# A change to a kernel

A Trainium2 kernel in raw Bass. Each change is traced through the code before it is run; then its result is given, and at the end why.

## The kernel

This version passes the check below. Parts that the changes do not touch are left out, as marked.

~~~python
# ... lines 1 to 5 stand in the diff
F32R = mybir.dt.float32r
ALU = mybir.AluOpType
ACT = mybir.ActivationFunctionType
AX = mybir.AxisListType
P = 128
EPS = 1e-5
NB, SEQ, D = 4, 512, 256
KD = D // P
NT = NB * SEQ // P
TPB = SEQ // P
NH, HN = 16, 16
SLOT = 32
HPG = P // HN
STACK = 3 * HN
# ... lines 20 to 29 stand in the diff
        return ctx.enter_context(nc.sbuf_tensor(f"ln_{name}_{tag}", shape, F32))
    stats = sb("stats", [P, tiles, 6])
    mean_var = sb("mean_var", [P, tiles, 2])
    var_eps = sb("var_eps", [P, tiles])
# ... lines 34 to 36 left out
    stats_done, aggregated, half_set, eps_added, rstd_ready, normed, transposed, hi_done, lo_done = (
        semaphore(f"ln_{s}_{tag}") for s in ("stats_done", "aggregated", "half_set", "eps_added", "rstd_ready",
                                             "normed", "transposed", "hi_done", "lo_done"))
    def statistics(dve, g):
        for n in range(g * group, (g + 1) * group):
            dve.bn_stats(stats[:, n, :], x_tok[:, n, :]).then_inc(stats_done, 1)
# ... lines 43 to 45 left out
    def constants(pool):
        pool.memset(minus_half[:], -0.5).then_inc(half_set, 1)
        pool.wait_ge(half_set, 1)
    def deviations(pool, g):
        c = slice(g * group, (g + 1) * group)
        pool.wait_ge(aggregated, (g + 1) * group)
        pool.tensor_scalar(var_eps[:, c], mean_var[:, c, 1], EPS, None, ALU.add).then_inc(eps_added, 1)
        pool.wait_ge(eps_added, g + 1)
        pool.tensor_tensor(rstd[:, c], var_eps[:, c], minus_half[:], ALU.pow).then_inc(rstd_ready, 1)
    def normalise(dve, g):
# ... lines 56 to 58 left out
        for t in range(group):
            n = g * group + t
            dve.tensor_scalar(xn[:, g % 2, t, :], x_tok[:, n, :], mean_var[:, n, 0:1], rstd[:, n:n + 1],
                              ALU.subtract, ALU.mult).then_inc(normed, 1)
    def transpose(pe, g):
        pe.wait_ge(normed, (g + 1) * group)
        if g >= turns:
            pe.wait_ge(lo_done, KD * (g - turns + 1))
# ... lines 67 to 71 left out
    def high_parts(act, g):
        act.wait_ge(transposed, g + 1)
        for k in range(KD):
            act.activation(xn_hi[:, k, g * cols:(g + 1) * cols], xt[g % turns][k][:], ACT.Copy).then_inc(hi_done, 1)
    def low_parts(dve, g):
        for k in range(KD):
            dve.wait_ge(hi_done, g * KD + k + 1)
# ... lines 79 to 86 stand in the diff
        xt = [[ctx.enter_context(nc.psum_tensor(f"ln_xt{i}{k}_a", [P, SEQ], F32)) for k in range(KD)]
              for i in range(2)]
        ln = layer_norm(nc, ctx, semaphore, "a", x_tok, ident, xn_hi, xn_lo, xt, NT, TPB)
        x_loaded = [semaphore(f"x_loaded{b}") for b in range(NB)]
        w_loaded, ident_zero, ident_ready, set_up, w_hi_ready, w_lo_ready = (semaphore(n) for n in (
            "w_loaded", "ident_zero", "ident_ready", "set_up", "w_hi_ready", "w_lo_ready"))
        block = ctx.enter_context(nc.Block())
        @block.sync
        def _(sp):
# ... lines 96 to 98 left out
            for dst, src in loads:
                sp.dma_start(dst, src).then_inc(w_loaded, 16)
            sp.wait_ge(w_loaded, 16 * len(loads))
        @block.gpsimd
        def _(pool):
            pool.memset(ident[:], 0.0).then_inc(ident_zero, 1)
# ... lines 105 to 117 left out
        def _(dve):
# ... lines 119 to 127 left out
            dve.wait_ge(w_hi_ready, 1)
            dve.tensor_tensor(w_lo[:], w_raw, f32(w_hi[:]), ALU.subtract).then_inc(w_lo_ready, 1)
# ... lines 130 to 136 left out
        def _(act):
            for g in range(NB):
                ln.high_parts(act, g)
                if g == 1:
                    act.wait_ge(w_loaded, 16 * len(loads))
                    act.activation(w_hi[:], w_raw, ACT.Copy).then_inc(w_hi_ready, 1)
def softmax_attention(nc, semaphore, w_hi, w_lo, k_stack, v_tok, bias_rows, x_tok, xn_hi, xn_lo, ident, ctx_tok):
# ... lines 144 to 149 left out
    with ExitStack() as ctx:
        def sb(name, shape, dt=F32):
            return ctx.enter_context(nc.sbuf_tensor(name, shape, dt))
        def psum(name, shape):
            return ctx.enter_context(nc.psum_tensor(name, shape, F32))
        def sem(name):
            return semaphore(name)
# ... lines 157 to 170 left out
        bias_added = sem("a_bias_added")
        proj_done = sem("a_proj_done")
        dense_hi_done = sem("a_dense_hi_done")
        dense_lo_done = sem("a_dense_lo_done")
        stacked = [[sem(f"a_stacked{i}{q}") for q in range(quads)] for i in range(2)]
        v_done = sem("a_v_done")
        v_copied = sem("a_v_copied")
        scores_done = sem("a_scores_done")
        max_done = sem("a_max_done")
        max_t_done = sem("a_max_t_done")
        max_hi_done = sem("a_max_hi_done")
        max_lo_done = sem("a_max_lo_done")
        max_rows = [sem(f"a_max_rows{q}") for q in range(quads)]
        scores_t_done = sem("a_scores_t_done")
        probs_done = sem("a_probs_done")
        pv_done = sem("a_pv_done")
        ctx_copied = sem("a_ctx_copied")
        ctx_t_done = sem("a_ctx_t_done")
        rden_done = sem("a_rden_done")
        ctx_done = sem("a_ctx_done")
        block = ctx.enter_context(nc.Block())
        @block.sync
        def _(sp):
            def stack(g, quad):
                i, hs = g % 2, slice(quad * 4, quad * 4 + 4)
                rows = slice(quad * 4 * HN, (quad + 1) * 4 * HN)
                sp.wait_ge(dense_hi_done, 2 * g + 2)
                sp.wait_ge(dense_lo_done, 2 * g + 2)
                if g >= 2:
                    sp.wait_ge(scores_t_done, 2 * ((g - 2) * chunks + (quad + 1) * TPB))
                for dst, w, parts in ((q_stack[i], 0, (dense_hi, dense_lo, dense_hi)),
                                      (k_stack[i], 1, (dense_hi, dense_hi, dense_lo))):
                    for r, src in enumerate(parts):
                        sp.dma_start(f32(dst[r * HN:(r + 1) * HN, hs, :]),
                                     f32(src[rows, i, w, :])).then_inc(stacked[i][quad], 16)
            def rows(g, quad):
                i, hs = g % 2, slice(quad * 4, quad * 4 + 4)
                for r, src, done in ((STACK, max_hi, max_hi_done), (STACK + 1, max_lo, max_lo_done)):
                    sp.wait_ge(done, quads * g + quad + 1)
                    sp.dma_start(f32(q_stack[i][r:r + 1, hs, :]), f32(src[:, quad, :])).then_inc(max_rows[quad], 16)
# ... lines 211 to 222 left out
        def _(pool):
            pool.tensor_tensor(x_tok[:], x_tok[:], bias_rows[:].unsqueeze(1).to_broadcast([P, NT, D]),
                               ALU.add).then_inc(bias_added, 1)
        @block.tensor
        def _(pe):
# ... lines 228 to 247 left out
            def transpose_max(g, quad):
                pe.wait_ge(max_done, g * tiles_per_group + (quad + 1) * tiles_per_quad)
                js = slice(quad * tiles_per_quad, (quad + 1) * tiles_per_quad)
                pe.transpose(misc[0:tiles_per_quad, 0:P], neg_max[:, g % 2, js], ident[:]).then_inc(max_t_done, 1)
# ... lines 252 to 404 left out
        def _(dve):
# ... lines 406 to 422 left out
            def normalise(q):
# ... lines 424 to 448 left out
def project_context(nc, semaphore, w, ctx_tok, ident, x_tok):
    with ExitStack() as ctx:
# ... lines 451 to 454 left out
        turned_done, copied_act, copied_dve, acc_done, added = (
            semaphore(s) for s in ("p_turned_done", "p_copied_act", "p_copied_dve", "p_acc_done", "p_added"))
# ... lines 457 to 485 left out
        def _(act):
            for b in range(NB):
                act.wait_ge(turned_done, b + 1)
                if b >= 2:
                    act.wait_ge(acc_done, 2 * (b - 1))
                act.activation(ctx_t[:, b % 2, 0, :], turned[b % 2][0][:], ACT.Copy).then_inc(copied_act, 1)
        @block.vector
        def _(dve):
            def copy(b):
                dve.wait_ge(turned_done, b + 1)
# ... lines 496 to 499 left out
            for b in range(NB):
                if b + 1 < NB:
                    copy(b + 1)
                for half in range(2):
# ... lines 504 to 506 left out
                    dve.tensor_tensor(x_tok[:, t:t + 2, :], acc[n % 4][:], x_tok[:, t:t + 2, :],
                                      ALU.add).then_inc(added, 1)
def norm_and_ffn(nc, semaphore, tag, weights, xn_hi, xn_lo, ident, x_tok, ahead=None):
    w_in_raw, w_in_hi, w_in_lo, w3, w2 = weights
    with ExitStack() as ctx:
        def sb(name, shape, dt=F32):
            return ctx.enter_context(nc.sbuf_tensor(f"f_{name}_{tag}", shape, dt))
        def psum(name, shape):
            return ctx.enter_context(nc.psum_tensor(f"f_{name}_{tag}", shape, F32))
        def sem(name):
            return semaphore(f"f_{name}_{tag}")
# ... lines 518 to 522 left out
        masked = sb("masked", [P, NT, NE])
# ... lines 524 to 542 left out
        ln = layer_norm(nc, ctx, semaphore, tag, x_tok, ident, xn_hi, xn_lo, xt, NT, TPB)
# ... lines 544 to 546 left out
        (rank_set, w_hi_ready, w_lo_ready, router_done, router_read, logits_done, route,
         gap_ready, ratio_ready, gates_ready, up_done, up_read, mid_done, mid_read, acc_done,
         summed_ready, tail_done, tail_read, rows_done, rows_added) = (sem(n) for n in names)
# ... lines 550 to 564 left out
        def _(pe):
            def router(g):
                tok, j = slice(g * SEQ, (g + 1) * SEQ), 0
                pe.wait_ge(ln.lo_done, KD * (g + 1))
# ... lines 569 to 603 left out
            pe.wait_ge(w_hi_ready, 1)
            pe.wait_ge(w_lo_ready, 1)
# ... lines 606 to 636 left out
        def _(act):
            act.activation(w_in_hi[:], w_in_raw[:], ACT.Copy).then_inc(w_hi_ready, 1)
            ln.high_parts(act, 0)
            def copy_logits(g):
# ... lines 641 to 643 left out
                act.activation(logit_rows[:, g % 2, :], rows[:], ACT.Copy).then_inc(router_read, 1)
# ... lines 645 to 663 left out
        def _(dve):
            dve.wait_ge(w_hi_ready, 1)
            dve.tensor_tensor(w_in_lo[:], w_in_raw[:], f32(w_in_hi[:]), ALU.subtract).then_inc(w_lo_ready, 1)
# ... lines 667 to 678 left out
            step = 1
            wide = [P, NT, NE]
            for pick in range(2):
                src = logits if pick == 0 else masked
                dve.wait_ge(route, step)
                dve.tensor_reduce(top[:, pick, :], src[:], AX.X, ALU.max).then_inc(route, 1)
                dve.wait_ge(route, step + 1)
                dve.tensor_tensor(same[:], src[:], top[:, pick, :].unsqueeze(2).to_broadcast(wide),
                                  ALU.is_equal).then_inc(route, 1)
                dve.wait_ge(route, step + 2)
                dve.tensor_tensor(ranked[:], same[:], rank[:].unsqueeze(1).to_broadcast(wide),
                                  ALU.mult).then_inc(route, 1)
                dve.wait_ge(route, step + 3)
                dve.tensor_reduce(first[:, pick, :], ranked[:], AX.X, ALU.max).then_inc(route, 1)
                dve.wait_ge(route, step + 4)
# ... lines 694 to 696 left out
                if pick == 0:
                    dve.wait_ge(route, step)
                    dve.scalar_tensor_tensor(masked[:], chosen[:, 0, :, :], -3.0e38, logits[:],
                                             ALU.mult, ALU.add).then_inc(route, 1)
                    step += 1
            dve.wait_ge(route, step)
            dve.tensor_tensor(gap[:], top[:, 1, :], top[:, 0, :], ALU.subtract).then_inc(gap_ready, 1)
            dve.wait_ge(ratio_ready, 1)
            dve.tensor_scalar(total[:], ratio[:], 1.0, None, ALU.add).then_inc(route, 1)
            dve.wait_ge(route, step + 1)
            dve.reciprocal(weight[:, 0, :], total[:]).then_inc(route, 1)
            dve.wait_ge(route, step + 2)
            dve.tensor_tensor(weight[:, 1, :], ratio[:], weight[:, 0, :], ALU.mult).then_inc(route, 1)
            dve.wait_ge(route, step + 3)
            for pick in range(2):
                dve.tensor_tensor(gates[:, pick, :, :], chosen[:, pick, :, :],
                                  weight[:, pick, :].unsqueeze(2).to_broadcast(wide), ALU.mult).then_inc(route, 1)
            dve.wait_ge(route, step + 5)
            dve.tensor_tensor(gates[:, 2, :, :], gates[:, 0, :, :], gates[:, 1, :, :], ALU.add).then_inc(gates_ready, 1)
# ... lines 716 to 720 left out
            dve.tensor_tensor(x_tok[0:NE, 0, :], rows[:, 0:D], x_tok[0:NE, 0, :], ALU.add).then_inc(rows_added, 1)
def norm_and_decay(nc, semaphore, w_beta, bias, xn_hi, xn_lo, ident, x_tok, beta_tok, keep_rows):
    with ExitStack() as ctx:
        def sb(name, shape, dt=F32):
            return ctx.enter_context(nc.sbuf_tensor(f"d_{name}", shape, dt))
        def sem(name):
            return semaphore(f"d_{name}")
# ... lines 728 to 740 stand in the diff
        @block.sync
        def _(sp):
            for i, b in enumerate(order):
                sp.wait_ge(keep_done, i + 1)
                sp.dma_start(keep_rows[:, b, :], keep[:, b, :]).then_inc(written, 16)
# ... lines 746 to 751 stand in the diff
        def _(pe):
            def turn(i):
                pe.wait_ge(beta_done, i + 1)
                b = order[i]
                for t in range(TPB):
                    last = pe.transpose(turned[:, b * TPB + t, :], beta_rows[:, b, t * P:(t + 1) * P],
                                        ident[0:LH, 0:LH])
                last.then_inc(turned_done, 1)
            pe.wait_ge(w_hi_ready, 1)
            pe.wait_ge(w_lo_ready, 1)
            for i, b in enumerate(order):
                if b == 0:
                    pe.wait_ge(ln.lo_done, KD)
# ... lines 765 to 769 left out
                last.then_inc(z_done, 1)
# ... lines 771 to 776 left out
        def _(act):
            act.activation(w_hi[:], w_beta[:], ACT.Copy).then_inc(w_hi_ready, 1)
            for i, b in enumerate(order):
                act.wait_ge(z_done, i + 1)
                act.activation(beta_rows[:, b, :], z[b][:], ACT.Sigmoid, bias=bias[:]).then_inc(beta_done, 1)
                if i == 0:
                    ln.high_parts(act, 0)
        @block.vector
        def _(dve):
            dve.wait_ge(w_hi_ready, 1)
            dve.tensor_tensor(w_lo[:], w_beta[:], f32(w_hi[:]), ALU.subtract).then_inc(w_lo_ready, 1)
            ln.statistics(dve, 0)
            ln.normalise(dve, 0)
# ... lines 790 to 796 stand in the diff
    pool.tensor_scalar(w_hi[:, :, part, :], w_raw[:, :, part, :], 1.0, 0.0, ALU.mult, ALU.add).then_inc(hi_done, 1)
    pool.wait_ge(hi_done, count)
    pool.tensor_tensor(w_lo[:, :, part, :], w_raw[:, :, part, :], f32(w_hi[:, :, part, :]),
                       ALU.subtract).then_inc(ready, 1)
def first_head_weights(semaphore, w_raw, w_hi, w_lo, w_heads, others):
    loaded, constants_loaded, hi_done, ready = (semaphore(n) for n in (
        "first_loaded", "first_constants_loaded", "first_hi_done", "first_ready"))
    def load(sp):
        sp.dma_start(w_raw[:], w_heads[0]).then_inc(loaded, 16)
        for dst, src in others:
            sp.dma_start(dst, src).then_inc(constants_loaded, 16)
        sp.wait_ge(constants_loaded, 16 * len(others))
    def split(pool):
        pool.wait_ge(loaded, 16)
# ... lines 811 to 824 stand in the diff
        def psum(name, shape=(P, SEQ)):
            return ctx.enter_context(nc.psum_tensor(f"l_{name}", list(shape), F32))
        def sem(name):
            return semaphore(f"l_{name}")
        Q, K, G, V = range(4)
        w_raw, w_hi, w_lo = head_weights
# ... lines 831 to 837 stand in the diff
        scale = sb("scale", [P, 2, 2 * TPB])
# ... lines 839 to 844 stand in the diff
        values = sb("values", [P, 4, TPB, PAIR])
        gated = sb("gated", [P, 4, SEQ])
        proj_q, proj_k, proj_gv, turn_q, turn_k, score_a, score_b, outp = (psum(n) for n in (
            "proj_q", "proj_k", "proj_gv", "turn_q", "turn_k", "score_a", "score_b", "outp"))
        proj = (proj_q, proj_k)
        turn = (turn_q, turn_k)
        w_loaded, consts_set, w_hi_done, w_ready = (sem(n) for n in (
            "w_loaded", "consts_set", "w_hi_done", "w_ready"))
        keep_loaded = [sem(f"keep_loaded{i}") for i in range(4)]
        q_proj, k_proj, g_proj, v_proj = (sem(n) for n in ("q_proj", "k_proj", "g_proj", "v_proj"))
        q_tap, k_tap, q_step, k_step, q_conv, k_conv = (sem(n) for n in (
            "q_tap", "k_tap", "q_step", "k_step", "q_conv", "k_conv"))
        q_act, k_act, gate_act = (sem(n) for n in ("q_act", "k_act", "gate_act"))
# ... lines 858 to 865 stand in the diff
            (q_proj, k_proj), (q_tap, k_tap), (q_step, k_step), (q_conv, k_conv), (q_act, k_act))
        block = ctx.enter_context(nc.Block())
        def wait(eng, semaphore, count):
            if not isinstance(count, int) or count > 0:
                eng.wait_ge(semaphore, count)
# ... lines 871 to 876 stand in the diff
            for k in range(BODY):
                step(0, k, k)
            with eng.Fori(1, PAIRS) as pair:
                for k in range(BODY):
                    step(pair, k, pair * BODY + k)
            for k in range(lags):
                step(PAIRS, k, UNITS + k)
        @block.sync
# ... lines 885 to 893 stand in the diff
                    if not (isinstance(nxt, int) and nxt >= PAIRS):
                        sp.dma_start(w_raw[:], w_heads[bass.ds(nxt, 1)]).then_inc(w_loaded, 16)
            for k in range(BODY):
                step(0, k, k)
            with sp.Fori(1, PAIRS - 1) as pair:
                for k in range(BODY):
                    step(pair, k, pair * BODY + k)
# ... lines 901 to 903 left out
        def _(pool):
# ... lines 905 to 907 left out
            pool.tensor_copy(diag[:, 0:P], ident[:]).then_inc(consts_set, 1)
            def split_weights(pair, part):
                if part == Q:
                    wait(pool, w_loaded, 16 * pair)
                wait_apart(pool, (q_proj, k_proj, g_proj, v_proj)[part], BODY * pair)
                split_head_weights(pool, w_raw, w_hi, w_lo, part, w_hi_done, 4 * (pair - 1) + part + 1, w_ready)
            def scales(v, k, w):
# ... lines 915 to 917 left out
                wait(pool, norm_done[w], v - 1)
                pool.tensor_tensor(small[:, 1, tiles], st[:, :, 1], st[:, :, 4], ALU.subtract)
                pool.tensor_tensor(small[:, 2, tiles], st[:, :, 2], st[:, :, 5], ALU.add).then_inc(stat_step[w], 1)
# ... lines 921 to 923 left out
                pool.tensor_scalar(small[:, 4, tiles], small[:, 2, tiles], 1.0 / DK, EPS, ALU.mult,
                                   ALU.add).then_inc(stat_step[w], 1)
                wait(pool, stat_step[w], 4 * v + 2)
                pool.tensor_tensor(small[:, 6, tiles], small[:, 3, tiles], quarter[:, tiles],
                                   ALU.mult).then_inc(stat_step[w], 1)
                pool.tensor_scalar(small[:, 5, tiles], small[:, 0, tiles], -0.5, 0.0, ALU.mult, ALU.add)
                wait(pool, stat_step[w], 4 * v + 3)
                pool.tensor_tensor(small[:, 7, tiles], small[:, 6, tiles], small[:, 4, tiles],
                                   ALU.add).then_inc(stat_step[w], 1)
                wait(pool, stat_step[w], 4 * v + 4)
                pool.tensor_tensor(scale[:, i, tiles], small[:, 7, tiles], minus_half[:, tiles],
                                   ALU.pow).then_inc(scales_ready[w], 1)
# ... lines 936 to 946 stand in the diff
                    nxt = pair + 1
                    for part in (Q, K, G):
                        split_weights(nxt, part)
            for k in range(BODY):
                step(0, k, k)
            with pool.Fori(1, PAIRS - 1) as pair:
                for k in range(BODY):
                    step(pair, k, pair * BODY + k)
            for k in range(BODY):
# ... lines 956 to 965 stand in the diff
                b, e = k // 2, k % 2
                tok, ch, j = slice(b * SEQ, (b + 1) * SEQ), slice(e * DK, (e + 1) * DK), 0
                for kd in range(KD):
                    for lhs, rhs in split_passes(w_hi[:, kd, part, ch], w_lo[:, kd, part, ch],
                                                 xn_hi[:, kd, tok], xn_lo[:, kd, tok]):
# ... lines 971 to 973 left out
            def project_values(k):
                b, half = k // 2, k % 2
                for t in range(2):
                    n = b * TPB + half * 2 + t
                    tok, j = slice(n * P, (n + 1) * P), 0
                    for kd in range(KD):
                        for lhs, rhs in split_passes(xn_hi[:, kd, tok], xn_lo[:, kd, tok],
                                                     w_hi[:, kd, V, :], w_lo[:, kd, V, :]):
                            last = pe.matmul(proj_gv[:, t * PAIR:(t + 1) * PAIR], lhs, rhs,
                                             start=(j == 0), stop=(j == 3 * KD - 1))
                            j += 1
# ... lines 985 to 991 stand in the diff
                for t in range(TPB):
                    last = pe.transpose(turn[w][:, t * P:(t + 1) * P], conv[:, w, k % 2, t * P:(t + 1) * P], ident[:])
                last.then_inc(turned[w], 1)
            def turn_back(v, w):
                wait(pe, norm_done[w], v + 1)
                for t in range(TPB):
                    last = pe.transpose(turn[w][:, t * P:(t + 1) * P], normed[:, w, t, :], ident[:])
                last.then_inc(returned[w], 1)
            def step(pair, k, u):
                if has(u, 1):
                    for w in range(2):
                        turn_tokens(u - 1, (k - 1) % BODY, w)
                if has(u, 2):
# ... lines 1005 to 1024 stand in the diff
                    wait(pe, values_done, u)
                    project(proj_gv, G, k).then_inc(g_proj, 1)
                if has(u, 1):
                    turn_back(u - 1, 0)
# ... lines 1029 to 1049 stand in the diff
                    wait(pe, gated_done, min(v + 2, UNITS) if isinstance(v, int) else v + 2)
                    wait(pe, added, v)
                    head = 2 * (pair if k >= 4 else pair - 1)
                    for t in range(2):
                        for e in range(2):
                            tok = slice((half * 2 + t) * P, (half * 2 + t + 1) * P)
                            last = pe.matmul(outp[:, t * D:(t + 1) * D], gated[:, (2 * w + e) % 4, tok],
# ... lines 1057 to 1062 left out
        def _(act):
            def tap(pair, k, u, w):
# ... lines 1065 to 1067 left out
                act.activation(conv[:, w, m, :], proj[w][:], ACT.Copy,
                               scale=par[:, h, (w + 1) * TAPS - 1:(w + 1) * TAPS]).then_inc(tap_sem[w], 1)
            def silu(pair, k, u, w):
                h, m = 2 * pair + k % 2, k % 2
                wait_apart(act, conv_sem[w], u + 1)
                act.activation(conv[:, w, m, :], conv[:, w, m, :], ACT.Silu,
                               bias=par[:, h, 2 * TAPS + w:2 * TAPS + w + 1]).then_inc(act_sem[w], 1)
            def normalise(v, k, w):
# ... lines 1076 to 1081 stand in the diff
                                          scale=scale[:, m, j:j + 1], bias=shift[:, m, j:j + 1])
                last.then_inc(norm_done[w], 1)
# ... lines 1084 to 1090 stand in the diff
                before = (u - 1, (k - 1) % BODY)
                if has(u, 0):
# ... lines 1093 to 1098 stand in the diff
                    normalise(*before, 1)
                if has(u, 0):
                    wait(act, g_proj, u + 1)
# ... lines 1102 to 1104 left out
                if has(u, 1):
                    norm_affine(*before, 0)
                if has(u, 0):
# ... lines 1108 to 1114 stand in the diff
                h, m = 2 * pair + k % 2, k % 2
                if s == 1:
                    wait(dve, tap_sem[w], u + 1)
# ... lines 1118 to 1120 left out
                ins = dve.scalar_tensor_tensor(conv[:, w, m, s:], proj[w][:, 0:SEQ - s], par[:, h, tap:tap + 1],
                                               conv[:, w, m, s:], ALU.mult, ALU.add)
                ins.then_inc(conv_sem[w] if s == TAPS - 1 else step_sem[w], 1)
            def mask(score, v, k, at, n):
# ... lines 1125 to 1131 stand in the diff
                if has(u, 1):
                    v, m = u - 1, (k - 1) % 2
                    for w in range(2):
# ... lines 1135 to 1139 left out
                if has(u, 2):
                    v = u - 2
                    wait(dve, decay_done, v + 1)
                    wait(dve, read_out, v - 1)
# ... lines 1144 to 1166 stand in the diff
                if has(u, 3):
                    v, r = u - 3, (k - 3) % 4
                    wait(dve, read_out, v + 1)
                    wait(dve, gate_act, v + 1)
                    wait(dve, out_done, v - 2 - (k - 3) % 2)
                    dve.tensor_tensor(gated[:, r, :], outp[:], gate[:, r, :], ALU.mult).then_inc(gated_done, 1)
                if has(u, 1):
                    scan((k - 1) % 4, [1, 2, 3]).then_inc(decay_done, 1)
                if has(u, 0):
# ... lines 1176 to 1178 left out
                    wait(dve, read_out, u - half - 6)
                    dve.tensor_tensor(
# ... lines 1181 to 1183 left out
                        ALU.mult).then_inc(values_done, 1)
                if has(u, 4):
                    v, kk = u - 4, (k - 4) % BODY
# ... lines 1187 to 1189 left out
                    dve.tensor_tensor(x_tok[:, n:n + 2, :], outp[:].rearrange("p (t d) -> p t d", t=2),
                                      x_tok[:, n:n + 2, :], ALU.add).then_inc(added, 1)
            dve.wait_ge(consts_set, 4)
            steps(dve, step, 5)
def store(nc, semaphore, x_tok, out):
    with ExitStack() as ctx:
        stored = semaphore("stored")
        block = ctx.enter_context(nc.Block())
        @block.sync
# ... lines 1199 to 1206 stand in the diff
        return held[-1]
    with ExitStack() as ctx:
        def sb(name, shape, dt=F32, scope=ctx):
            return scope.enter_context(nc.sbuf_tensor(name, shape, dt))
        x_tok = sb("x_tok", [P, NT, D])
        ident = sb("ident", [P, P])
        xn_hi = sb("xn_hi", [P, KD, NB * SEQ], F32R)
        xn_lo = sb("xn_lo", [P, KD, NB * SEQ], F32R)
# ... lines 1215 to 1219 left out
        with ExitStack() as first:
# ... lines 1221 to 1223 left out
            with ExitStack() as attn:
# ... lines 1225 to 1229 left out
                loads = ((raw, w_qkv), (proj_w[:], w_proj), (bias_rows[:], b_proj.to_broadcast([P, D])),
                         (ffn[0][:], w_in), (ffn[3][:], w_mid), (ffn[4][:], w_out), (beta_w[:], w_beta),
                         (beta_bias[:], b_beta))
                load_and_norm(nc, semaphore, loads, x, ident, x_tok, xn_hi, xn_lo, qkv, k_stack, v_tok)
                softmax_attention(nc, semaphore, qkv[1], qkv[2], k_stack, v_tok, bias_rows, x_tok, xn_hi, xn_lo,
                                  ident, ctx_tok)
            project_context(nc, semaphore, proj_w, ctx_tok, ident, x_tok)
        with ExitStack() as second:
            head_weights = (sb("head_raw", [P, KD, 4, 2 * DK], scope=second),
# ... lines 1239 to 1255 stand in the diff
def kernel(**inputs):
    import numpy as np
    import concourse.bacc as bacc
    from concourse.bass_utils import run_bass_kernel_spmd
    def by_channel(a):
        return np.ascontiguousarray(a.reshape(-1, P, a.shape[-1]).transpose(1, 0, 2))
# ... lines 1262 to 1268 left out
    arrays = {
# ... lines 1270 to 1274 left out
        "w_mid": by_channel(a["L0_ffn_w3"].T),
        "w_out": by_channel(a["L0_ffn_w2"].T),
        "w_beta": by_channel(a["L0_attn_b_Wb"]),
        "b_beta": a["L0_attn_b_bb"][:, None],
        "w_heads": heads.transpose(2, 1, 0, 3, 4),
        "w_o": by_channel(a["L0_attn_b_Wo"]),
# ... lines 1281 to 1286 stand in the diff
            for n, v in arrays.items()}
    out = nc.dram_tensor("out", (NB, SEQ, D), F32, kind="ExternalOutput").ap()
    build(nc, out=out, **args)
    return run_bass_kernel_spmd(nc, [arrays], core_ids=[0]).results[0]["out"]
~~~

## The check

Each version is built for the chip and then run in the instruction-level simulator with its race detector on. The run must end, and the outputs must be finite and agree with the reference within bounds. A version can fail by a data race, a semaphore race, a deadlock, NaN or inf, wrong values, a read of memory that it has not written, or a refusal by the build. The simulator fills memory that was never written with NaN and refuses most reads of bytes that still belong to an earlier tile. The race detector takes semaphore waits and drains, with what follows from them, as order. Queue order serves between TensorE's matmuls and transposes, except in the row-tile case below; on another engine it does not order a compute instruction's write after an earlier compute instruction's read, whatever the distance. It also counts as data races, when nothing orders them, two engines on one PSUM bank and 32-partition quadrant, reads included; two matmuls from different row tiles of one tiling mode into one bank and quadrant; and two Pool instructions in which different Q7 cores both read or both write the same 16 partitions, the cores being counted from each operand's start partition. A wait on an engine's compute instruction covers its earlier compute instructions. Most reads of SBUF or PSUM bytes last written under another tensor's name are refused, padding included.

## Change 1, to the kernel above

~~~diff
--- before.py
+++ after.py
@@ -1,5 +1,4 @@
 from contextlib import ExitStack
-from types import SimpleNamespace
 import concourse.bass as bass
 from concourse import mybir
 F32 = mybir.dt.float32
@@ -20,10 +19,13 @@
 SOFT_SCALE = float(HN) ** -0.5
 NE = 8
 LH, DK, TAPS = 16, 128, 4
+HALF = SEQ // 2
 def f32(ap):
     return ap.bitcast(F32)
 def split_passes(hi_a, lo_a, hi_b, lo_b):
     return ((hi_a, hi_b), (hi_a, lo_b), (lo_a, hi_b))
+class Steps:
+    pass
 def layer_norm(nc, ctx, semaphore, tag, x_tok, ident, xn_hi, xn_lo, xt, tiles, group):
     cols, turns = group * P, len(xt)
     def sb(name, shape):
@@ -79,8 +81,10 @@
             c = slice(g * cols, (g + 1) * cols)
             dve.tensor_tensor(xn_lo[:, k, c], xt[g % turns][k][:], f32(xn_hi[:, k, c]),
                               ALU.subtract).then_inc(lo_done, 1)
-    return SimpleNamespace(statistics=statistics, constants=constants, deviations=deviations, normalise=normalise,
-                           transpose=transpose, high_parts=high_parts, low_parts=low_parts, lo_done=lo_done)
+    steps = Steps()
+    steps.statistics, steps.normalise, steps.low_parts, steps.lo_done = statistics, normalise, low_parts, lo_done
+    steps.constants, steps.deviations, steps.transpose, steps.high_parts = constants, deviations, transpose, high_parts
+    return steps
 def load_and_norm(nc, semaphore, loads, x, ident, x_tok, xn_hi, xn_lo, qkv, k_stack, v_tok):
     w_raw, w_hi, w_lo = qkv
     with ExitStack() as ctx:
@@ -728,13 +732,14 @@
         w_hi = sb("w_hi", [P, KD, LH], F32R)
         w_lo = sb("w_lo", [P, KD, LH], F32R)
         beta_rows = sb("beta_rows", [LH, NB, SEQ])
-        keep = sb("keep", [LH, NB, SEQ])
+        keep = sb("keep", [LH, NB, SEQ + HALF])
+        zeros = sb("zeros", [LH, HALF])
         z = [ctx.enter_context(nc.psum_tensor(f"d_z{b}", [LH, SEQ], F32)) for b in range(NB)]
         turned = ctx.enter_context(nc.psum_tensor("d_turned", [P, NT, LH], F32))
         xt = [[ctx.enter_context(nc.psum_tensor(f"d_xt{k}", [P, P], F32)) for k in range(KD)]]
         ln = layer_norm(nc, ctx, semaphore, "c", x_tok, ident, xn_hi, xn_lo, xt, 1, 1)
-        w_hi_ready, w_lo_ready, z_done, beta_done, keep_done, turned_done, copied, written = (
-            sem(n) for n in ("w_hi_ready", "w_lo_ready", "z_done", "beta_done", "keep_done", "turned_done",
+        zeros_set, w_hi_ready, w_lo_ready, z_done, beta_done, kept, keep_done, turned_done, copied, written = (
+            sem(n) for n in ("zeros_set", "w_hi_ready", "w_lo_ready", "z_done", "beta_done", "kept", "keep_done", "turned_done",
                              "copied", "written"))
         block = ctx.enter_context(nc.Block())
         order = list(range(1, NB)) + [0]
@@ -746,6 +751,7 @@
             sp.wait_ge(written, 16 * NB)
         @block.gpsimd
         def _(pool):
+            pool.memset(zeros[:], 0.0).then_inc(zeros_set, 1)
             ln.constants(pool)
             ln.deviations(pool, 0)
         @block.tensor
@@ -790,7 +796,12 @@
             ln.low_parts(dve, 0)
             for i, b in enumerate(order):
                 dve.wait_ge(beta_done, i + 1)
-                dve.tensor_scalar(keep[:, b, :], beta_rows[:, b, :], -1.0, 1.0, ALU.mult, ALU.add).then_inc(keep_done, 1)
+                dve.tensor_scalar(keep[:, b, 0:SEQ], beta_rows[:, b, :], -1.0, 1.0, ALU.mult, ALU.add).then_inc(kept, 1)
+                dve.wait_ge(kept, i + 1)
+                if i == 0:
+                    dve.wait_ge(zeros_set, 1)
+                dve.tensor_tensor_scan(keep[:, b, SEQ:], keep[:, b, HALF:SEQ], zeros[:], 1.0, ALU.mult,
+                                       ALU.add).then_inc(keep_done, 1)
             dve.wait_ge(turned_done, NB)
             dve.tensor_copy(beta_tok[:], turned[:]).then_inc(copied, 1)
 def split_head_weights(pool, w_raw, w_hi, w_lo, part, hi_done, count, ready):
@@ -811,14 +822,17 @@
         for part in range(4):
             split_head_weights(pool, w_raw, w_hi, w_lo, part, hi_done, part + 1, ready)
         pool.wait_ge(ready, 4)
-    return SimpleNamespace(load=load, split=split)
-def linear_attention(nc, semaphore, head_weights, w_heads, wo, par, norm, xn_hi, xn_lo, ident, beta_tok, keep_rows, x_tok):
+    steps = Steps()
+    steps.load, steps.split = load, split
+    return steps
+def linear_attention(nc, semaphore, head_weights, w_heads, wo, par, norm, k_norm, xn_hi, xn_lo, ident, beta_tok, keep_rows, x_tok):
     PAIRS, BODY = LH // 2, 2 * NB
     UNITS = PAIRS * BODY
     PAIR = 2 * DK
-    WIDTH = [SEQ - i * P for i in range(TPB)]
-    START = [0, 512, 1024, 896]
+    WIDTH = [HALF - i * P % HALF for i in range(TPB)]
+    START = [0, 2 * HALF, HALF, 2 * HALF + P]
     CAUSAL = sum(WIDTH)
+    FIRST = HALF // P
     with ExitStack() as ctx:
         def sb(name, shape, dt=F32):
             return ctx.enter_context(nc.sbuf_tensor(f"l_{name}", shape, dt))
@@ -831,7 +845,7 @@
         minus_half = sb("minus_half", [P, 2 * TPB])
         quarter = sb("quarter", [P, 2 * TPB])
         diag = sb("diag", [P, SEQ])
-        keep = sb("keep", [P, 4, SEQ])
+        keep = sb("keep", [P, 4, SEQ + HALF])
         conv = sb("conv", [P, 2, 2, SEQ])
         stats = sb("stats", [P, 2, 2 * TPB, 6])
         small = sb("small", [P, 8, 2 * TPB])
@@ -839,6 +853,9 @@
         shift = sb("shift", [P, 2, 2 * TPB])
         normed = sb("normed", [P, 2, TPB, DK])
         qk = sb("qk", [P, 2, 2, SEQ])
+        k_tok = sb("k_tok", [P, 2, 3, FIRST, DK])
+        q_late = sb("q_late", [P, 4, HALF])
+        state = sb("state", [P, 2, DK])
         decay = sb("decay", [P, CAUSAL])
         masked = sb("masked", [P, 2, CAUSAL])
         gate = sb("gate", [P, 4, SEQ])
@@ -858,8 +875,10 @@
         turned, stats_done, stat_step, scales_ready, norm_done, returned, qk_ready = (
             (sem(f"{n}_q"), sem(f"{n}_k")) for n in (
                 "turned", "stats_done", "stat_step", "scales_ready", "norm_done", "returned", "qk_ready"))
-        score_a_done, score_b_done, score_c_done = (sem(n) for n in ("score_a_done", "score_b_done", "score_c_done"))
-        decay_done, masked_a, masked_b, masked_c = (sem(n) for n in ("decay_done", "masked_a", "masked_b", "masked_c"))
+        score_a_done, score_b_done = (sem(n) for n in ("score_a_done", "score_b_done"))
+        decay_done, masked_a, masked_b = (sem(n) for n in ("decay_done", "masked_a", "masked_b"))
+        k_scaled, k_shifted, k_decayed, q_decayed, state_done = (sem(n) for n in (
+            "k_scaled", "k_shifted", "k_decayed", "q_decayed", "state_done"))
         values_done, read_out, gated_done, out_done, added = (sem(n) for n in (
             "values_done", "read_out", "gated_done", "out_done", "added"))
         proj_sem, tap_sem, step_sem, conv_sem, act_sem = (
@@ -871,6 +890,8 @@
         def wait_apart(eng, semaphore, count):
             wait(eng, semaphore, count)
             eng.nop(nofuse=True)
+        def keep_count(pair, k):
+            return 16 * (2 * (pair if k >= 1 else pair - 1) + (k - 1) % BODY // 4 + 1)
         def has(u, lag):
             return not isinstance(u, int) or 0 <= u - lag < UNITS
         def steps(eng, step, lags):
@@ -885,9 +906,10 @@
         def _(sp):
             def step(pair, k, u):
                 wait(sp, decay_done, u - 3)
+                wait(sp, q_decayed, u - 3)
                 b, e = k // 2, k % 2
                 row = keep_rows[bass.ds(2 * pair + e, 1), b, :]
-                sp.dma_start(keep[:, k % 4, :], row.to_broadcast([P, SEQ])).then_inc(keep_loaded[k % 4], 16)
+                sp.dma_start(keep[:, k % 4, :], row.to_broadcast([P, SEQ + HALF])).then_inc(keep_loaded[k % 4], 16)
                 if k == BODY - 1:
                     wait(sp, w_ready, 4 * pair)
                     nxt = pair + 1
@@ -936,11 +958,34 @@
                 wait(pool, scales_ready[w], 2 * v + 1)
                 pool.tensor_tensor(shift[:, i, tiles], small[:, 5, tiles], scale[:, i, tiles],
                                    ALU.mult).then_inc(scales_ready[w], 1)
+            def decayed(v, k, rows_in):
+                m, r = k % 2, k % 4
+                wide = [P, FIRST, DK]
+                wait(pool, norm_done[1], v + 1)
+                wait(pool, score_b_done, v - 1)
+                pool.tensor_tensor(k_tok[:, m, 0], normed[:, 1, 0:FIRST, :],
+                                   k_norm[:, 0, :].unsqueeze(1).to_broadcast(wide), ALU.mult).then_inc(k_scaled, 1)
+                wait(pool, keep_loaded[r], rows_in)
+                wait(pool, qk_ready[0], v + 1)
+                wait(pool, read_out, v - 3)
+                pool.tensor_tensor(q_late[:, r, :], qk[:, 0, m, HALF:], keep[:, r, SEQ:],
+                                   ALU.mult).then_inc(q_decayed, 1)
+                wait(pool, k_scaled, v + 1)
+                pool.tensor_tensor(k_tok[:, m, 1], k_tok[:, m, 0],
+                                   k_norm[:, 1, :].unsqueeze(1).to_broadcast(wide), ALU.add).then_inc(k_shifted, 1)
+                wait(pool, k_shifted, v + 1)
+                wait_apart(pool, decay_done, v + 1)
+                for i in range(FIRST):
+                    at = START[i] + WIDTH[i] - 1
+                    last = pool.tensor_scalar(k_tok[:, m, 2, i, :], k_tok[:, m, 1, i, :], decay[:, at:at + 1], None,
+                                              ALU.mult)
+                last.then_inc(k_decayed, 1)
             pool.wait_ge(consts_set, 4)
             def step(pair, k, u):
                 if has(u, 1):
                     for w in range(2):
                         scales(u - 1, (k - 1) % BODY, w)
+                    decayed(u - 1, (k - 1) % BODY, keep_count(pair, k))
                 if k == 0 and not isinstance(pair, int):
                     split_weights(pair, V)
                 if k == BODY - 1 and has(u, 0):
@@ -956,10 +1001,12 @@
                 u = (PAIRS - 1) * BODY + k
                 for w in range(2):
                     scales(u - 1, (k - 1) % BODY, w)
+                decayed(u - 1, (k - 1) % BODY, keep_count(PAIRS - 1, k))
                 if k == 0:
                     split_weights(PAIRS - 1, V)
             for w in range(2):
                 scales(UNITS - 1, BODY - 1, w)
+            decayed(UNITS - 1, BODY - 1, keep_count(PAIRS, 0))
         @block.tensor
         def _(pe):
             def project(out, part, k):
@@ -985,7 +1032,7 @@
                 return last
             def score(out, at, i, par_):
                 return pe.matmul(out[:, at:at + WIDTH[i]], qk[:, 1, par_, i * P:(i + 1) * P],
-                                 qk[:, 0, par_, i * P:SEQ], start=True, stop=True)
+                                 qk[:, 0, par_, i * P:i * P + WIDTH[i]], start=True, stop=True)
             def turn_tokens(v, k, w):
                 wait(pe, act_sem[w], v + 1)
                 wait(pe, qk_ready[w], v)
@@ -1005,20 +1052,27 @@
                     v, m = u - 2, k % 2
                     for w in range(2):
                         wait(pe, qk_ready[w], v + 1)
-                    wait(pe, masked_c, v)
-                    score(score_a, 0, 0, m).then_inc(score_a_done, 1)
+                    wait(pe, masked_a, v)
+                    score(score_a, 0, 0, m)
+                    score(score_a, HALF, 2, m).then_inc(score_a_done, 1)
+                    wait(pe, masked_b, v)
+                    wait(pe, state_done, v)
                     score(score_b, 0, 1, m)
-                    score(score_b, WIDTH[1], 3, m).then_inc(score_b_done, 1)
+                    score(score_b, P, 3, m)
+                    wait(pe, k_decayed, v + 1)
+                    kk = (k - 2) % BODY
+                    wait(pe, values_done, v + 1 - kk % 2)
+                    for i in range(FIRST):
+                        last = pe.matmul(score_b[:, 2 * P:2 * P + DK], k_tok[:, m, 2, i, :],
+                                         values[:, kk // 2, i, kk % 2 * DK:(kk % 2 + 1) * DK],
+                                         start=(i == 0), stop=(i == FIRST - 1))
+                    last.then_inc(score_b_done, 1)
                 if has(u, 0):
                     for w in range(2):
                         if k == 0:
                             wait(pe, w_ready, 4 * (pair - 1) + w + 1)
                         wait(pe, conv_sem[w], u)
                         project(proj[w], w, k).then_inc(proj_sem[w], 1)
-                if has(u, 2):
-                    v, m = u - 2, k % 2
-                    wait(pe, masked_a, v + 1)
-                    score(score_a, 0, 2, m).then_inc(score_c_done, 1)
                 if has(u, 0):
                     if k == 0:
                         wait(pe, w_ready, 4 * (pair - 1) + G + 1)
@@ -1029,21 +1083,27 @@
                 if has(u, 3):
                     v, kk = u - 3, (k - 3) % BODY
                     m, e, c = kk % 2, kk % 2, kk // 2
-                    wait(pe, masked_c, v + 1)
+                    wait(pe, masked_b, v + 1)
+                    wait(pe, state_done, v + 1)
+                    wait(pe, q_decayed, v + 1)
                     wait(pe, values_done, v + 2 - kk % 2)
                     wait(pe, added, v - 1)
-                    for i in reversed(range(TPB)):
-                        last = pe.matmul(outp[:, i * P:SEQ], values[:, c, i, e * DK:(e + 1) * DK],
-                                         masked[:, m, START[i]:START[i] + WIDTH[i]],
-                                         start=(i == TPB - 1), stop=(i == 0), skip_group_check=True)
+                    for i in (3, 2, None, 1, 0):
+                        if i is None:
+                            pe.matmul(outp[:, HALF:SEQ], state[:, m, :], q_late[:, kk % 4, :], start=False, stop=False,
+                                      skip_group_check=True)
+                        else:
+                            last = pe.matmul(outp[:, i * P:i * P + WIDTH[i]], values[:, c, i, e * DK:(e + 1) * DK],
+                                             masked[:, m, START[i]:START[i] + WIDTH[i]],
+                                             start=(i == TPB - 1), stop=(i == 0), skip_group_check=True)
                     last.then_inc(read_out, 1)
-                if has(u, 1):
-                    turn_back(u - 1, 1)
                 if has(u, 0):
                     if k == 0:
                         wait(pe, w_ready, 4 * (pair - 1) + V + 1)
                     wait(pe, gate_act, u + 1)
                     project_values(k).then_inc(v_proj, 1)
+                if has(u, 1):
+                    turn_back(u - 1, 1)
                 if has(u, 4):
                     v, kk = u - 4, (k - 4) % BODY
                     w, half = kk // 2, kk % 2
@@ -1076,6 +1136,8 @@
                 m = k % 2
                 wait(act, scales_ready[w], 2 * v + 2)
                 wait(act, returned[w], v)
+                if w == 1:
+                    wait(act, k_scaled, v)
                 for t in range(TPB):
                     j = w * TPB + t
                     last = act.activation(normed[:, w, t, :], turn[w][:, t * P:(t + 1) * P], ACT.Identity,
@@ -1084,7 +1146,9 @@
             def norm_affine(v, k, w):
                 m = k % 2
                 wait(act, returned[w], v + 1)
-                wait(act, score_c_done, v - 1)
+                wait(act, score_b_done, v - 1)
+                if w == 0:
+                    wait(act, q_decayed, v - 1)
                 act.activation(qk[:, w, m, :], turn[w][:], ACT.Identity, scale=norm[:, 2 * w:2 * w + 1],
                                bias=norm[:, 2 * w + 1:2 * w + 2]).then_inc(qk_ready[w], 1)
             def step(pair, k, u):
@@ -1093,6 +1157,11 @@
                     tap(pair, k, u, 0)
                 if has(u, 1):
                     normalise(*before, 0)
+                if has(u, 2):
+                    v = u - 2
+                    wait(act, masked_b, v + 1)
+                    wait(act, read_out, v - 1)
+                    act.activation(state[:, k % 2, :], score_b[:, 2 * P:2 * P + DK], ACT.Copy).then_inc(state_done, 1)
                 if has(u, 0):
                     tap(pair, k, u, 1)
                 if has(u, 1):
@@ -1108,7 +1177,7 @@
                     silu(pair, k, u, 1)
                 if has(u, 1):
                     norm_affine(*before, 1)
-            steps(act, step, 1)
+            steps(act, step, 2)
         @block.vector
         def _(dve):
             def convolve(pair, k, u, w, s):
@@ -1125,7 +1194,7 @@
                 return dve.tensor_tensor(masked[:, k % 2, at:at + n], score[:, 0:n], decay[:, at:at + n], ALU.mult)
             def scan(r, tiles):
                 for i in tiles:
-                    last = dve.tensor_tensor_scan(decay[:, START[i]:START[i] + WIDTH[i]], keep[:, r, i * P:SEQ],
+                    last = dve.tensor_tensor_scan(decay[:, START[i]:START[i] + WIDTH[i]], keep[:, r, i * P:i * P + WIDTH[i]],
                                                   diag[:, 0:WIDTH[i]], 0.0, ALU.mult, ALU.add)
                 return last
             def step(pair, k, u):
@@ -1144,23 +1213,18 @@
                     wait(dve, score_a_done, v + 1)
                     mask(score_a, v, k, 0, 512).then_inc(masked_a, 1)
                     wait(dve, score_b_done, v + 1)
-                    mask(score_b, v, k, 512, 512).then_inc(masked_b, 1)
+                    mask(score_b, v, k, SEQ, CAUSAL - SEQ).then_inc(masked_b, 1)
                 if has(u, 0):
                     convolve(pair, k, u, 0, 1)
-                if has(u, 2):
-                    v = u - 2
-                    wait(dve, score_c_done, v + 1)
-                    mask(score_a, v, k, 1024, CAUSAL - 1024).then_inc(masked_c, 1)
-                if has(u, 0):
                     convolve(pair, k, u, 0, 2)
                     convolve(pair, k, u, 1, 1)
                     convolve(pair, k, u, 0, 3)
                     convolve(pair, k, u, 1, 2)
                 if has(u, 1):
                     v, kk = u - 1, (k - 1) % BODY
-                    rounds = 2 * (pair if k >= 1 else pair - 1) + kk // 4 + 1
-                    wait(dve, keep_loaded[kk % 4], 16 * rounds)
-                    wait(dve, masked_c, v)
+                    wait(dve, keep_loaded[kk % 4], keep_count(pair, k))
+                    wait(dve, masked_b, v)
+                    wait(dve, k_decayed, v)
                     scan(kk % 4, [0])
                 if has(u, 0):
                     convolve(pair, k, u, 1, 3)
@@ -1199,8 +1263,8 @@
         def _(sp):
             sp.dma_start(out.rearrange("b (t p) d -> p (b t) d", p=P), x_tok[:]).then_inc(stored, 16)
             sp.wait_ge(stored, 16)
-def build(nc, x, w_qkv, w_proj, b_proj, w_in, w_mid, w_out, w_beta, b_beta, w_heads, w_o, params, norms, out, stage=9):
-    keep_rows = nc.dram_tensor("keep_rows", [LH, NB, SEQ], F32, kind="Internal").ap()
+def build(nc, x, w_qkv, w_proj, b_proj, w_in, w_mid, w_out, w_beta, b_beta, w_heads, w_o, params, norms, k_norms, out):
+    keep_rows = nc.dram_tensor("keep_rows", [LH, NB, SEQ + HALF], F32, kind="Internal").ap()
     held = []
     def semaphore(name):
         held.append(nc.alloc_semaphore(name))
@@ -1239,17 +1303,19 @@
                             sb("head_hi", [P, KD, 4, 2 * DK], F32R, second),
                             sb("head_lo", [P, KD, 4, 2 * DK], F32R, second))
             wo = sb("wo", [P, LH, D], scope=second)
+            k_norm = sb("k_norm", [P, 2, DK], scope=second)
             par = sb("par", [P, LH, 2 * (TAPS + 1)], scope=second)
             norm = sb("norm", [P, 4], scope=second)
             beta_tok = sb("beta_tok", [P, NT, LH], scope=second)
             ahead = first_head_weights(semaphore, *head_weights, w_heads,
-                                       ((par[:], params), (norm[:], norms), (wo[:], w_o)))
+                                       ((par[:], params), (norm[:], norms), (k_norm[:], k_norms.to_broadcast([P, 2, DK])),
+                                        (wo[:], w_o)))
             norm_and_ffn(nc, semaphore, "b", ffn, xn_hi, xn_lo, ident, x_tok, ahead)
             nc.clear_and_free_semaphores(held)
             nc.all_engine_barrier()
             held.clear()
             norm_and_decay(nc, semaphore, beta_w, beta_bias, xn_hi, xn_lo, ident, x_tok, beta_tok, keep_rows)
-            linear_attention(nc, semaphore, head_weights, w_heads, wo, par, norm, xn_hi, xn_lo, ident, beta_tok,
+            linear_attention(nc, semaphore, head_weights, w_heads, wo, par, norm, k_norm, xn_hi, xn_lo, ident, beta_tok,
                              keep_rows, x_tok)
         norm_and_ffn(nc, semaphore, "d", ffn, xn_hi, xn_lo, ident, x_tok)
         store(nc, semaphore, x_tok, out)
@@ -1281,6 +1347,7 @@
         "params": np.concatenate(taps + biases, axis=-1).transpose(1, 0, 2),
         "norms": np.stack([a[f"L0_attn_b_{n}"] for n in ("qn_w", "qn_b", "kn_w", "kn_b")], axis=1),
     }
+    arrays["k_norms"] = np.stack([a["L0_attn_b_kn_w"], a["L0_attn_b_kn_b"]])[None]
     arrays = {n: np.ascontiguousarray(v) for n, v in arrays.items()}
     nc = bacc.Bacc("TRN2", target_bir_lowering=False, num_devices=1)
     args = {n: nc.dram_tensor(n, v.shape, mybir.dt.from_np(v.dtype), kind="ExternalInput").ap()
~~~

### Trace

1. Hunks in order.
   - `Steps` replaces `SimpleNamespace`.
   - `norm_and_decay`: `keep` grows to `[LH, NB, 768]`; new `zeros`, `zeros_set`, `kept` and a scan into columns 512..767.
   - `linear_attention`: new `WIDTH`/`START`/`CAUSAL`, `k_tok`, `q_late`, `state`, and five semaphores. `score_c_done` and `masked_c` go.
   - SP gains a `q_decayed` wait. Pool gains `decayed`.
   - PE: scores are repacked, a state product is put into `score_b[:, 256:384]`, `outp` gains a state term, and `turn_back(u-1, 1)` moves after `project_values`.
   - ACT gains a state copy and new waits, with lag 2. DVE has two masks instead of three.
   - `build`/`kernel`: `k_norms` is added and `stage` goes.

2. `Steps`. The old namespace held eight names. The new lines set four and four: statistics, normalise, low_parts, lo_done, constants, deviations, transpose, high_parts. `load` and `split` are both set. Nothing is missing.

3. `norm_and_decay`. Ten targets meet ten strings, in the same order. For i=0, `tensor_scalar` writes 0:512 and increments `kept` to 1; DVE waits for 1 and for `zeros_set`, then scans `keep[256:512]` with initial 1.0. So column 512+t holds the product of keep over 256..256+t. `keep_done` on the scan covers the earlier write, and SP stores 768 columns per row. Both scan inputs start at partition 0. Each row is whole before `written`.

4. Geometry. HALF=256. `WIDTH` = [256, 128, 256, 128], `START` = [0, 512, 256, 640], CAUSAL = 768, FIRST = 2. Tiles 0 and 2 fill `score_a` 0..511 and match decay 0..511. Tiles 1 and 3 fill `score_b` 0..255 and match decay 512..767. `mask(score_b, v, k, SEQ, CAUSAL - SEQ)` reads 256 columns. The queries are `i*P:i*P+WIDTH[i]`: 0..255, 128..255, 256..511, 384..511. Every decay byte is written by a scan.

5. Is the algebra right? For j≤255 and t≥256 the decay splits into prod(j+1..255) times prod(256..t). The first factor is the last column of decay tile i: `at` = 255 for i=0 and 639 for i=1. The second is `keep[:, r, SEQ:]`. State = k_tok.T @ values gives [key, value]; `state` as stationary with `q_late` gives [value, tokens], the shape of the other `outp` terms. `k_tok` is normed×weight+bias from `k_norms` rows `kn_w`, `kn_b`, the same vectors as `norm[:, 2:4]`. The values agree.

6. PSUM bits. In `outp`, i=3 starts and clears the bank; i=2 overwrites 256..383 and adds 384..511; the state term adds over 256..511; i=1 overwrites 128..255; i=0 overwrites 0..127 and adds 128..255. The Trainium skill's PSUM page states that a matmul without `first_mm` adds where the bit is set and overwrites where it is clear, so this is sound. In `score_b`, `score(score_b, P, 3, m)` is finished before the state pair starts, and only that pair accumulates.

7. Bank sharing on `score_b`: PE writes, DVE masks, ACT copies. DVE waits `score_b_done, v + 1`, set by the state product. ACT waits `masked_b, v + 1`. The next PE write waits `wait(pe, state_done, v)` and `masked_b`. `score_a` waits `masked_a, v`. No two engines can meet in either bank.

8. `k_tok` reuse on Pool. Can unit v write slot m while Pool's own unit v-2 still reads it? `score_b_done ≥ v-1` means the PE product of unit v-2 ended; PE had waited `k_decayed` for that unit, and that wait covers Pool's earlier instructions. PE's read of slice 2 is covered likewise. The reads after writes have `k_scaled` and `k_shifted`.

9. `normed[:, 1]`: Pool reads after `norm_done[1]`; ACT's next write waits `k_scaled, v`. `qk[:, 0, m]`: Pool reads it, and `norm_affine` for w=0 waits `q_decayed, v - 1`, i.e. through unit v-2, the previous user of m. Score reads of qk end at `score_b_done, v - 1`, which replaces `score_c_done`. `q_late[r]`: four slots; `read_out, v - 3` covers unit v-4. `state[m]`: `read_out, v - 1` covers unit v-2.

10. `decay`. DVE's scan for v waits `masked_b, v` and `k_decayed, v`, so masks and Pool reads of unit v-1 are over. Pool waits `decay_done, v + 1`. `keep` slot: SP at u waits `decay_done` and `q_decayed` ≥ u-3, covering unit u-4. `keep_count` for k=1, pair 0 is 16; k=5 gives 32; pair 1, k=0 gives 16·(0+1+1)=32; tail (PAIRS, 0) gives 16·2·PAIRS. These match two loads per slot per pair, and the earlier load of a slot has completed before the next is issued.

11. `values` for the state product: tiles 0 and 1 come from the even unit of the block, so the count v+1-kk%2 is exact. The overwrite waits `read_out, u - half - 6`; state products precede their `outp` matmuls on PE, so `read_out` covers them.

12. Deadlock, middle step u. PE's state product for u-2 needs Pool's step u-1, which needs ACT's `norm_done[1]` and `qk_ready[0]` and DVE's `decay_done` of step u-1. Those need PE step u-1 only up to `turn_back(u-2, 0)` and `outp`. ACT's state copy at u needs DVE masks of step u, which come before convolution, and PE scores, which come before projection.
    - At k=0 Pool runs `decayed(u-1)` before splitting V, while PE waits for V at `project_values`. `decayed` needs `normalise(…, 1)`, `turn_back(u-1, 0)` and a scan that waits for `read_out` from `outp`: all earlier on PE. No cycle.
    - The moved `turn_back(u-1, 1)` feeds only `norm_affine(…, 1)`, last in ACT's step. The gate activation line is left out; `wait(act, g_proj, u + 1)` shows it sits before `norm_affine(…, 0)`.

13. First and last trips. At u=0 `has(u, 1)` is false. At u=1 Pool's waits of v-1 and v-3 are not positive and are skipped. ACT now has two tail steps: UNITS runs unit UNITS-1's norms and UNITS-2's state; UNITS+1 runs state UNITS-1, where `has(u, 1)` is false. Pool adds a final `decayed(UNITS - 1, …)`.

14. Operands and loads. Pool touches only SBUF. ACT reads PSUM and writes SBUF. `k_norms` [1, 2, 128] is broadcast, and `constants_loaded` counts `len(others)`, now four. SBUF grows by 4+6+4+1+1-2-4 = 10 KiB; FFN weight sizes are left out, so the total cannot be formed. Known tensors come to about 180 KiB of about 208 usable. `stage` is dropped from the signature; no printed line uses it.

15. No fault was found. The riskiest access is ACT's read of the state in `score_b`, closed by `wait(act, masked_b, v + 1)` and `wait(pe, state_done, v)`. What remains open is space and unseen lines. The forecast is a pass.

Verdict before the run: it passes the check (chance of passing: 80 in 100).

### Result

The version passed the check.

## Why change 1 passed

A near version failed with a data race:

~~~text
PsumBankConflict: PSUM bank conflict (core 0): Activation READ(l_score_b) and the earlier DVE READ(l_score_b) both use PSUM bank 6, partitions 0-31, and nothing orders them: the earlier instruction is DVE instruction #519 and engine Activation is only synchronized with DVE instructions through #513.
Prior Instruction I-7921 : DVE TensorTensor wait:S[l_score_b_done]>=1 out=[dt.float32@l_masked_set+512:[[1536, 128], [1, 256]]] in=[dt.float32@l_score_b_set:[[512, 128], [1, 256]], dt.float32@l_decay_set+512:[[768, 128], [1, 256]]] op=AluOpType.mult  update:S[l_masked_b]++1
[cut]
~~~

From that version to this one:

~~~diff
--- before.py
+++ after.py
@@ -1160,5 +1160,5 @@
                 if has(u, 2):
                     v = u - 2
-                    wait(act, score_b_done, v + 1)
+                    wait(act, masked_b, v + 1)
                     wait(act, read_out, v - 1)
                     act.activation(state[:, k % 2, :], score_b[:, 2 * P:2 * P + DK], ACT.Copy).then_inc(state_done, 1)
~~~

The easiest place to break is PSUM bank `l_score_b`, which now serves three engines. PE writes the tile 1 and tile 3 scores to columns 0..255 and the state product to 256..383. DVE reads the first part in `mask(score_b, v, k, SEQ, CAUSAL - SEQ)`. ACT reads the second part into `state`.

The columns are disjoint, but the check counts two engines on one bank and quadrant as a race, reads included, and the PSUM page says the same of the hardware.

In the near version ACT's only wait on this unit's use of the bank was `score_b_done, v + 1`, the semaphore that also releases DVE, so both reads could run together. Its message names that pair: Activation READ and the DVE TensorTensor that waits `S[l_score_b_done]>=1` and updates `S[l_masked_b]`, instruction #519, with Activation synchronized only through #513.

Here `wait(act, masked_b, v + 1)` puts ACT after that mask. PE waits `masked_b, v` and `state_done, v` before its next write, so the next `score_b_done` also implies that ACT's copy is over, and DVE's next mask follows it. The simulator's pass says nothing about the chip; not run there.

The trace in hindsight. The forecast was right. Step 7 decided it: it lists PE, DVE and ACT on `score_b` and cites `masked_b, v + 1` for ACT; step 15 names that very read as the riskiest access, and the near version's message bears this out. Step 7 leaves unsaid that DVE's next mask follows ACT's copy through PE's `state_done, v`.

Recounted: `WIDTH` sums to 768, SBUF grows by 10 KiB, and the tail `keep_count` is 16·2·PAIRS.

Step 12 infers the place of the gate activation, a left-out line, from the printed `wait(act, g_proj, u + 1)`, and step 14 could not form the space total. The pass settles both for this build and simulation.

To carry over. When a new result is packed into free columns of a PSUM bank that another engine already reads, check that the two readers are ordered against each other in both directions, not merely each after the matmul.
